# A change to a kernel

A Trainium2 kernel in raw Bass. Each change is traced through the code before it is run; then its result is given, and at the end why.

## The kernel

This version passes the check below. Parts that the changes do not touch are left out, as marked.

~~~python
from contextlib import ExitStack
import concourse.bass as bass
from concourse import mybir
ALU = mybir.AluOpType
ACT = mybir.ActivationFunctionType
AX = mybir.AxisListType
F32 = mybir.dt.float32
F32R = mybir.dt.float32r
U32 = mybir.dt.uint32
P = 128
BLK = 512
TPB = BLK // P
EPS = 1e-5
def build_kernel(nc, d, out):
    S, D = d["L0_attn_h_t"].shape[1:]
    NT = S // P
# ... lines 17 to 25 left out
    with ctx:
# ... lines 27 to 30 left out
        ps = ctx.enter_context(nc.psum_tensor("ps", [P, 8, BLK], F32))
# ... lines 32 to 143 left out
        s_const, s_zero, s_unit = sem("s_const"), sem("s_zero"), sem("s_unit")
# ... lines 145 to 147 left out
        s_a_ps, s_wah, s_wal, s_kb_ps, s_kb = sem("s_a_ps"), sem("s_wah"), sem("s_wal"), sem("s_kb_ps"), sem("s_kb")
        s_bkm = sem("s_bkm")
        s_kk_ps, s_cq_ps, s_val_ps = sem("s_kk_ps"), sem("s_cq_ps"), sem("s_val_ps")
        s_kkh, s_cqh, s_kk, s_cq, s_val, s_qcol = (sem(n) for n in ("s_kkh", "s_cqh", "s_kk", "s_cq", "s_val", "s_qcol"))
        s_g_ps, s_g, s_b_ps, s_gb, s_gbias = sem("s_g_ps"), sem("s_g"), sem("s_b_ps"), sem("s_gb"), sem("s_gbias")
        RING = NT
        CPB = NT // 2
        NBLK = H * NB
        NCHUNK = NBLK * CPB
        NG = P // C
        NW = NT // (2 * NG)
        LEAD = CPB + 2
        KLEAD = NB
        def row_pairs(n, slot):
            lin = CPB * n + slot + LEAD
            return [lin] if lin < NCHUNK else []
        def key_parts(n, slot):
            return [n + KLEAD] if slot == 0 and n + KLEAD < H * NB else []
        U = 7
        A_BANK = (4, 2)
        KB_AT = H * C1
        prob = sb("prob", [P, RING, BLK])
        part_sb = sb("part", [P, 2, NG, BLK])
        pair = sb("pair", [P, 2, BLK])
        den_sb = sb("den_sb", [P, BLK])
        den = sb("den", [P, 2, TPB])
        mx = sb("mx", [P, 2, TPB, 4])
        sums_sb = sb("u_sb", [P, 2, BLK])
        rden = sb("rden", [P, 2, TPB])
        s_aside = sem("s_aside")
        s_kps, s_kh, s_key = sem("s_kps"), sem("s_kh"), sem("s_key")
        s_mps, s_mrd, s_sel = sem("s_mps"), sem("s_mrd"), sem("s_nmx")
        s_shift = sem("s_shift")
        s_sc, s_exp, s_pv, s_sum = sem("s_sc"), sem("s_exp"), sem("s_pv"), sem("s_sum")
        s_late, s_pair = sem("s_late"), sem("s_pair")
        def begun(n):
            return 4 if n == 0 else 5 * n + 3
        def paired(n):
            return 5 * n + 9
        s_join = sem("s_join")
        s_usb, s_ops, s_rden, s_acc = sem("s_usb"), sem("s_ops"), sem("s_rden"), sem("s_acc")
        s_ones, s_densb, s_dend = sem("s_ones"), sem("s_densb"), sem("s_dend")
        s_den_ps, DEN_PS0 = s_place, 1
        JOINED = NBLK - 4
        BANK, BEFORE, holds = {}, {}, {}
        def place_item(item, bank):
            BANK[item], BEFORE[item], holds[bank] = bank, holds.get(bank), item
        turn = 0
        for x in range(2 * LEAD):
            place_item(("rows", x), 3 + x % 4)
        for n in range(NBLK):
            todo = []
            for slot in range(CPB):
                for lin in row_pairs(n, slot):
                    todo += [("rows", 2 * lin), ("rows", 2 * lin + 1)]
# ... lines 203 to 209 stand in the diff
                if (slot == 6 and n == NBLK - 3) or (slot == 3 and n == NBLK - 2):
                    todo.append(("out", n - 3))
                if slot == 1 and n == NBLK - 2:
                    todo.append(("sums", n - 2))
                if slot == 6 and 2 <= n < NBLK - 2:
                    todo.append(("sums", n - 2))
                if slot == 6 and n == NBLK - 2:
                    todo.append(("out", n - 2))
            for item in todo:
                place_item(item, 3 + turn % 4)
                turn += 1
        for item, bank in ((("sums", NBLK - 3), 4), (("out", NBLK - 3), 6), (("sums", NBLK - 2), 5), (("norm", 0), 3),
                           (("out", NBLK - 2), 5), (("sums", NBLK - 1), 6), (("norm", 1), 4), (("out", NBLK - 1), 5)):
            place_item(item, bank)
        attn.close()
        late = ctx.enter_context(ExitStack())
        def sb(name, shape, dt=F32):
            return late.enter_context(nc.sbuf_tensor(name, shape, dt))
        hT_hi = sb("hT_hi", [P, S], F32R)
        hT_lo = sb("hT_lo", [P, S], F32R)
        w_hi = [sb(f"w_hi{n}", [P, E * M1], F32R) for n in range(3)]
        with ExitStack() as over:
            w_lo = [over.enter_context(nc.sbuf_tensor(f"w_lo{n}", [P, E * M1], F32R)) for n in range(3)]
        w_raw = [sb(f"w_raw{n}", [P, E * M1]) for n in range(3)]
        cen = emb[:, :, :].rearrange("p (b t) d -> p b (t d)", b=2).rearrange("p b (h a) -> p b h a", a=A)
        prb_hT = hT[:, :, :].rearrange("p (b x) n -> p b (x n)", b=2).rearrange("p b (h a) -> p b h a", a=A)
        prb = [prb_hT[:, 0], prb_hT[:, 1], prb2[:, :, :]]
        nrm = [sb("nrm0", [P, H1, A]), hid0[:, :, :].rearrange("p x n -> p (x n)").rearrange("p (h a) -> p h a", a=A), nrm2]
        phalf = [t.rearrange("p (h a) -> p h a", a=A // 2)
                 for t in (sel[:, :, :, :].rearrange("p j k c -> p (j k c)"), up_x[:, :, :].rearrange("p j n -> p (j n)"))]
        tmax = sb("tmax", [P, 2, H1])
        tsum = sb("tsum", [P, 2, H1])
        trec = sb("trec", [P, 2, H1])
        yT, zz = w_out, w_oT
        asum = sb("asum", [P, 4, HP])
        apart = sb("apart", [P, HP, NT])
        top1 = sb("top1", [P, TPB, E])
        idx1 = sb("idx1", [P, TPB, E], U32)
        idf1 = sb("idf1", [P, 2, TPB, E])
        pd = sb("pd", [P, 2, 4, TPB])
        eq = sb("eq", [P, 4, TPB, E])
        gw = sb("gw", [P, NB, TPB, E])
        def layernorm(tag, wait_x, whole, by_scalar=NB, signals=None, first=0):
            names = ("st", "mv", "ve", "rstd", "hn", "ps", "hT", "lo") + (("nmr", "hns") if by_scalar < NB else ())
            s = signals or {n: sem(f"s_{tag}_{n}") for n in names}
            def normed(eng, b):
                if b < by_scalar:
                    eng.wait_ge(s["hn"], TPB * (first + b + 1))
                else:
                    eng.wait_ge(s["hns"], TPB * (b - by_scalar + 1))
            def on_vector_stats(dve, b):
# ... lines 261 to 263 left out
                if b >= 2:
                    dve.wait_ge(s["rstd"], first + b - 1)
                    if b - 2 >= by_scalar:
                        dve.wait_ge(s["nmr"], 2 * (b - 2 - by_scalar) + 1)
                for i in range(TPB):
                    dve.wait_ge(s["st"], TPB * (first + b) + i + 1)
                    dve.bn_aggr(mv[:, b % 2, i, :], stats[:, b % 2, i, :]).then_inc(s["mv"], 1)
            def on_gpsimd(pool, b):
                pool.wait_ge(s["mv"], TPB * (first + b + 1))
# ... lines 273 to 275 left out
                pool.wait_ge(s["ve"], first + b + 1)
                pool.tensor_tensor(rstd[:, b % 2, :], vare[:, b % 2, :], mhalf[:, :], ALU.pow).then_inc(s["rstd"], 1)
                if b >= by_scalar:
                    pool.tensor_scalar(nmr[:, b % 2, :], mv[:, b % 2, :, 0], -1.0, None, ALU.mult).then_inc(s["nmr"], 1)
                    pool.wait_ge(s["nmr"], 2 * (b - by_scalar) + 1)
                    pool.wait_ge(s["rstd"], first + b + 1)
                    pool.tensor_tensor(nmr[:, b % 2, :], nmr[:, b % 2, :], rstd[:, b % 2, :], ALU.mult).then_inc(s["nmr"], 1)
            def norm(eng, b):
                if b >= by_scalar:
                    eng.wait_ge(s["nmr"], 2 * (b - by_scalar + 1))
                else:
                    eng.wait_ge(s["rstd"], first + b + 1)
# ... lines 288 to 300 left out
            def on_scalar(act, b, bank):
                act.wait_ge(s["ps"], first + b + 1)
# ... lines 303 to 306 left out
            def on_vector_lo(dve, b, bank):
                cols = slice(b * BLK, (b + 1) * BLK)
                dve.wait_ge(s["hT"], first + b + 1)
# ... lines 310 to 344 left out
        def pieces(c):
            first, behind = c * P, (c + 1) * P
            return [(e, max(e * M1, first) - first, min((e + 1) * M1, behind) - first)
                    for e in range(E) if e * M1 < behind and (e + 1) * M1 > first]
# ... lines 349 to 354 left out
        GATE_STEPS, READ_SCORES, DIFF = 11, 2, 4
# ... lines 356 to 367 left out
        with nc.Block() as block:
# ... lines 369 to 458 left out
            def _(act):
# ... lines 460 to 496 left out
                def queries_hi(b, bank):
                    act.wait_ge(s_cq_ps, b + 1)
                    act.activation(q_rows[:, b, :], ps[:, bank, :], ACT.Identity, bias=unit[:, B_CQM:B_CQM + 1],
                                   scale=unit[:, M_CQ:M_CQ + 1]).then_inc(s_cqh, 1)
                def absorbed_hi(m):
                    act.wait_ge(s_a_ps, m + 1)
                    act.copy(wa_hi[:, 4 * m:4 * (m + 1), :], ps[:, A_BANK[m], :].rearrange("p (h c) -> p h c", h=4)).then_inc(s_wah, 1)
                def folded():
                    for m in range(2):
                        act.wait_ge(s_g_ps, m + 1)
                        act.copy(proj[:, 4 * m:4 * (m + 1), :], ps[:, BANK["folded", m], :].rearrange("p (h n) -> p h n", h=4)).then_inc(s_g, 1)
                def keys_hi(e, bank):
                    h, b = e // NB, e % NB
                    if e == 4 * NB:
                        act.wait_ge(s_kb, 4)
# ... lines 512 to 514 left out
                def sums(n):
                    act.wait_ge(s_pv, NW * (n + 1))
                    if n >= 3:
                        act.wait_ge(s_ops, n - 2)
                    act.copy(u_sb[n % 3].rearrange("r (i p) -> r i p", i=TPB),
                             ps[:, U, :].rearrange("r (p i) -> r i p", i=TPB)).then_inc(s_usb, 1)
                def sums_out(n):
                    act.wait_ge(s_ones, n + 1)
                    if n >= 1:
                        act.wait_ge(s_dend, 16 * n)
                    if n < NBLK - 1:
                        act.copy(den_sb[:, 0:P], ps[:, BANK["sums", n], 0:P]).then_inc(s_densb, 1)
                    else:
                        act.copy(den_sb[:, :].rearrange("r (i p) -> r i p", i=TPB),
                                 ps[:, BANK["sums", n], :].rearrange("r (p i) -> r i p", i=TPB)).then_inc(s_densb, 1)
                def exponential(n, t):
                    g = NT * n + t
                    act.wait_ge(s_sc, g + 1)
                    if g >= RING and t == 0:
                        act.wait_ge(s_pv, NW * (n - 1) + 1)
                        act.wait_ge(s_sum, begun(n - 1))
                    elif g >= RING and t == 2 * NG:
                        act.wait_ge(s_pv, NW * n)
                        if n < NBLK - 1:
                            act.wait_ge(s_late, 16 * n)
                        else:
                            act.wait_ge(s_pair, 2 * n - 1)
                    elif g >= RING and t == 3 * NG:
                        act.wait_ge(s_pair, 2 * n)
                    act.activation(prob[:, g % RING, :], ps[:, g % 3, :], ACT.Exp, scale=SCALE).then_inc(s_exp, 1)
                rows_T(0)
                rows_T(1)
                act.wait_ge(s_bkm, 1)
                act.wait_ge(s_bkm, 2)
                latents_hi(0, 0)
                act.wait_ge(s_zero, 3)
                weights_T(0)
                weights_T(1)
                latents_hi(1, U)
                queries_hi(0, 3)
                rows_T(2)
                absorbed_hi(0)
                rows_T(3)
                act.wait_ge(s_kb, 2)
                keys_hi(0, 3)
                keys_hi(1, 5)
                weights_T(2)
                latents_hi(2, 0)
# ... lines 563 to 572 stand in the diff
                            sums(n - 1)
                        if t == (14 if n < NBLK - 2 else 4) and n >= 2:
                            sums_out(n - 2)
                        if t == 10 and n == NBLK - 1:
                            sums_out(n - 1)
                        if t % 2 == 0 and t >= 2:
                            for e in key_parts(n, t // 2 - 1):
# ... lines 580 to 586 stand in the diff
                            ln0_act(act, 0, 3)
                ln0_act(act, 1, 4)
                sums_out(NBLK - 1)
                sums(NBLK - 1)
                act.wait_ge(s_an_ps, 1)
                act.wait_ge(s_aside, NB + 1)
                act.copy(anchors2[0:A, 0:A], ps[0:A, 0, 0:A]).then_inc(s_an, 1)
                act.copy(anchors2[A:P, A:P], ps[0:A, 0, 0:A]).then_inc(s_an, 1)
                act.activation(gate0T[:, :], ps[:, 0, AT_GATE:AT_GATE + E], ACT.Copy, scale=1.0 / S).then_inc(s_an, 1)
                act.wait_ge(s_up_ps, 1)
                act.copy(up_x[:, :, :], ps[:, 7, :].rearrange("p (j n) -> p j n", j=E // 2)).then_inc(s_upx, 1)
                ln0_act(act, 2, 3)
                def anchors_hi(m):
                    act.wait_ge(s_wa_ps, m + 1)
                    act.copy(w_a_hi[:, m * BLK:(m + 1) * BLK], ps[:, 7 - 2 * m, :]).then_inc(s_wa2, 1)
                def values1(r):
                    act.wait_ge(s_wv_ps, r + 1)
                    act.copy(w_v[:, bass.ds(8 * (r // 2) + r % 2, 4, step=2), :],
                             ps[:, V_BANK[r], :].rearrange("p (h n) -> p h n", h=4)).then_inc(s_wv, 1)
                def hidden(b):
                    act.wait_ge(s_h0_ps, b + 1)
                    if b >= 2:
                        act.wait_ge(s_y0_ps, b - 1)
                    act.activation(hid0[:, b % 2, :], ps[:, 6 + b % 2, :], ACT.Gelu, bias=sel_b[:, :]).then_inc(s_h0, 1)
                for m in range(2):
                    act.wait_ge(s_wo_ps, m + 1)
                    act.copy(w_oT[:, 4 * m:4 * (m + 1), :], ps[:, 1 + m, :].rearrange("p (h n) -> p h n", h=4)).then_inc(s_wo, 1)
                anchors_hi(0)
                anchors_hi(1)
                act.wait_ge(s_gv, 2)
                act.activation(g8[:, EXPD, :], g8[:, TOP, :], ACT.Exp, bias=g1[:, 0:1], accum_out=g1[:, 1:2]).then_inc(s_ge, 1)
                act.activation(warm[:, :], ones_row[:, 0:1], ACT.Gelu)
                ln0_act(act, 3, 4)
                act.wait_ge(s_sd_ps, 1)
                act.copy(sel_dT[:, :], ps[:, 3, 0:P]).then_inc(s_sdT, 1)
                values1(0)
                act.wait_ge(s_gb_ps, 1)
                act.copy(gb[:, :], ps[0:E, 0, AT_GB:AT_GB + P]).then_inc(s_gbc, 1)
                act.wait_ge(s_selb, 1)
                hidden(0)
                act.wait_ge(s_tw, 1)
                act.activation(sel_uT[:, :], ps[:, 2, 0:D], ACT.Copy, scale=top_w[:, :]).then_inc(s_suT, 1)
                act.wait_ge(s_b0_ps, 1)
                act.copy(bias0[:, :], ps[:, 0, AT_BIAS:AT_BIAS + D]).then_inc(s_b0, 1)
                hidden(1)
                hidden(2)
                hidden(3)
                act.activation(warm[:, :], ones_row[:, 0:1], ACT.Exp)
# ... lines 635 to 718 left out
            def _(pool):
# ... lines 720 to 767 left out
                def columns(b):
                    pool.wait_ge(s_cq, b + 1)
# ... lines 770 to 772 left out
                def add_bias(b):
                    pool.wait_ge(s_gbias, 1)
                    xb = X[:, TPB * b:TPB * (b + 1), :]
                    pool.tensor_tensor(xb, xb, g_bias[:, :].unsqueeze(1).to_broadcast([P, TPB, D]), ALU.add).then_inc(s_aside, 1)
                def spread_row(r, rows):
                    v = spread_f[r:r + rows, :, :]
# ... lines 779 to 792 left out
                def tiles(n, first, count):
                    at = (NT * n + first) % RING
                    return prob[:, at:at + count, :]
# ... lines 796 to 892 left out
            def _(dve):
# ... lines 894 to 910 left out
                def queries_lo(b, bank):
                    dve.wait_ge(s_cqh, b + 1)
                    dve.scalar_tensor_tensor(out=q_rows[:, b, :], in0=ps[:, bank, :], scalar=unit[:, B_CQ:B_CQ + 1],
                                             in1=q_rows[:, b, :].bitcast(F32), op0=ALU.add, op1=ALU.subtract).then_inc(s_cq, 1)
                def absorbed_lo(m):
                    dve.wait_ge(s_wah, m + 1)
                    heads = slice(4 * m, 4 * (m + 1))
                    dve.tensor_tensor(wa_lo[:, heads, :], ps[:, A_BANK[m], :].rearrange("p (h c) -> p h c", h=4),
                                      wa_hi[:, heads, :].bitcast(F32), ALU.subtract).then_inc(s_wal, 1)
# ... lines 920 to 925 left out
                def chunk_max(lin):
                    n, c = lin // CPB, lin % CPB
                    if lin < LEAD:
                        at = 2 * (c // TPB)
                        dve.wait_ge(s_mps, 2 * lin + 2)
                        dve.tensor_reduce(mx[:, n % 2, c % TPB, at:at + 2], ps[:, BANK["rows", 2 * lin]:BANK["rows", 2 * lin] + 2, :], AX.X,
                                          ALU.max).then_inc(s_mrd, 2)
                        return
                    for j in range(2):
                        at = 2 * (c // TPB) + j
                        dve.wait_ge(s_mps, 2 * lin + j + 1)
                        dve.tensor_reduce(mx[:, n % 2, c % TPB, at:at + 1], ps[:, BANK["rows", 2 * lin + j], :], AX.X,
                                          ALU.max).then_inc(s_mrd, 1)
                def minus_max(n):
                    dve.wait_ge(s_mrd, 2 * CPB * (n + 1))
# ... lines 941 to 951 left out
                def key_biases(m, bank):
                    heads = slice(4 * m, 4 * (m + 1))
                    dve.wait_ge(s_kb_ps, m + 1)
                    dve.tensor_scalar(kcol[:, heads], ps[:, bank, KB_AT + 4 * m:KB_AT + 4 * (m + 1)], unit[:, E_SH:E_SH + 1], None,
                                      ALU.add).then_inc(s_kb, 1)
                    dve.wait_ge(s_kb, 2 * m + 1)
                    dve.tensor_scalar(kcol_m[:, heads], kcol[:, heads], unit[:, M_KEY:M_KEY + 1], None, ALU.mult).then_inc(s_kb, 1)
                def values():
                    dve.wait_ge(s_val_ps, 1)
                    dve.tensor_tensor(val[:, :, :], ps[:, U, :].rearrange("p (t c) -> p t c", c=C),
                                      b_v[:, :].unsqueeze(1).to_broadcast([P, NT, C]), ALU.add).then_inc(s_val, 1)
# ... lines 963 to 965 left out
                        dve.reciprocal(rden[:, n % 2, :], den[:, n % 2, :]).then_inc(s_rden, 1)
                    else:
                        dve.wait_ge(s_den_ps, DEN_PS0 + 1)
                        dve.reciprocal(rden[:, n % 2, :], ps[:, BANK["sums", n], 0:TPB]).then_inc(s_rden, 1)
                def accumulate(n):
                    k = n % NB
                    dve.wait_ge(s_ops, n + 1)
                    if n < NB:
                        dve.wait_ge(s_aside, k + 1)
                    dve.wait_ge(s_rden, n + 1)
                    for i in range(TPB):
                        xt = X[:, TPB * k + i, :]
                        last = dve.scalar_tensor_tensor(out=xt, in0=ps[:, BANK["out", n], i * P:(i + 1) * P], scalar=rden[:, n % 2, i:i + 1], in1=xt,
                                                        op0=ALU.mult, op1=ALU.add)
                    last.then_inc(s_acc, 1)
                dve.memset(qr_at[:, :, :], 0.0).then_inc(s_zero, 1)
                dve.memset(w_cq[:, SH:P], 0.0)
                dve.memset(uqT[:, :, :], 0.0).then_inc(s_zero, 1)
                dve.memset(ukT[:, :, :], 0.0).then_inc(s_zero, 1)
                norm_stats(0)
                norm_stats(1)
                norm(0)
                norm_stats(2)
                norm(1)
                norm_stats(3)
                norm(2)
                dve.wait_ge(s_bkm, 1)
                dve.wait_ge(s_bkm, 2)
                latents_lo(0, 0)
                norm(3)
                latents_lo(1, U)
                queries_lo(0, 3)
                absorbed_lo(0)
                key_biases(0, 6)
                keys_lo(0, 3)
                keys_lo(1, 5)
                latents_lo(2, 0)
                chunk_max(0)
                latents_lo(3, 2)
                chunk_max(1)
                keys_lo(2, U)
                keys_lo(3, 0)
                for lin in range(2, CPB):
                    chunk_max(lin)
                    if lin == 4:
                        dve.wait_ge(s_b_ps, 1)
                        dve.wait_ge(ld_w, 16 * N_LD_W)
# ... lines 1013 to 1022 stand in the diff
                        for lin in lins:
                            chunk_max(lin)
                        for e in key_parts(n, slot - 1):
                            keys_lo(e, BANK["keys", e])
                        if slot == 1 and n < 2:
                            queries_lo(n + 2, BANK["queries", n + 2])
                        if slot == 2 and n == 0:
                            values()
                        if CPB * (n + 2) - 1 in lins:
                            minus_max(n + 1)
                        if slot == 1 and 4 <= n < NBLK - 2:
                            denominators(n - 4)
                            accumulate(n - 4)
                        if (slot == 6 and n == NBLK - 3) or (slot == 3 and n == NBLK - 2):
                            denominators(n - 3)
                            accumulate(n - 3)
                        if slot == 6 and n == NBLK - 2:
                            denominators(n - 2)
                            accumulate(n - 2)
                            ln0_stats(dve, 0)
                        if n == NBLK - 2 and slot == 7:
                            late_sums(n, 0)
                            late_sums(n, 1)
                        if n == NBLK - 1:
                            if slot == 0:
                                ln0_norm(dve, 0)
                            elif slot == 3:
                                denominators(n - 2)
                                accumulate(n - 2)
                                ln0_stats(dve, 1)
                            elif slot == 5:
                                ln0_norm(dve, 1)
                            elif slot == 7:
                                denominators(n - 1)
                                accumulate(n - 1)
                                ln0_stats(dve, 2)
                ln0_norm(dve, 2)
                denominators(NBLK - 1)
                accumulate(NBLK - 1)
                ln0_stats(dve, 3)
                dve.wait_ge(ln0["hT"], NB + 3)
                dve.tensor_reduce(hsum[:, NB:NB + 1], hsum[:, 0:NB - 1], AX.X, ALU.add).then_inc(s_pooled, 1)
                ln0_norm(dve, 3)
                dve.wait_ge(s_pool_ps, 1)
                dve.wait_ge(s_pooled, 1)
                dve.tensor_tensor(pooled[:, :], ps[:, 0, AT_POOL:AT_POOL + 1], hsum[:, NB:NB + 1], ALU.add).then_inc(s_pooled, 1)
                done = [0]
                def step(ins):
# ... lines 1071 to 1166 left out
                def gate_top(b):
                    first = GATE_STEPS * b
# ... lines 1169 to 1173 left out
                    dve.wait_ge(s_d1, first + 1)
# ... lines 1175 to 1177 left out
                    dve.wait_ge(s_d1, first + READ_SCORES)
                    dve.tensor_copy(idf1[:, b % 2, :, :], idx1[:, :, :]).then_inc(s_d1, 1)
                    dve.tensor_tensor(pd[:, b % 2, 0, :], top1[:, :, 1], top1[:, :, 0], ALU.subtract).then_inc(s_d1, 1)
                def gate_weights(b):
                    first = GATE_STEPS * b
                    dve.wait_ge(s_d1, first + DIFF)
# ... lines 1184 to 1188 left out
                    dve.wait_ge(s_d1, first + 8)
# ... lines 1190 to 1192 left out
                    dve.wait_ge(s_d1, first + 10)
# ... lines 1194 to 1221 left out
                    if by_product(n):
                        dve.wait_ge(s_bp, sum(by_product(x) for x in range(n + 1)))
                        gates_of = ps[:, 4 + n % 2, :]
                    else:
                        dve.wait_ge(ld_gall[n % GR], g_count(n))
                        gates_of = g_all[:, n % GR, :]
                    if n >= 2:
                        dve.wait_ge(s_hlo, n - 1)
                    dve.tensor_tensor(hid[:, n % 2, :], gates_of, prod[:, n % 2, :], ALU.mult).then_inc(s_hid, 1)
                    if n == 0:
                        ln2_norm(dve, 3)
                    elif n == 1:
                        gate_weights(1)
                    elif n == 2:
                        gate_top(2)
                    elif n == 3:
                        ln2_lo(dve, 3, NORM_BANK[3])
                    elif n == 4:
                        gate_weights(2)
                    elif n == 6:
                        gate_top(3)
                    elif n == 7:
                        gate_weights(3)
                    elif n in (8, 10, 12):
                        gates_lo(n // 2 - 3)
                    if n % CH == 8 and n > CH or n == NS - 1:
                        o = n // CH if n == NS - 1 else n // CH - 1
                        dve.wait_ge(s_yt_ps, o + 1)
                        xb = X[:, TPB * o:TPB * (o + 1), :]
                        dve.tensor_tensor(xb, ps[:, 7, :].rearrange("p (i n) -> p i n", i=TPB), xb, ALU.add).then_inc(s_x4, 1)
            @block.tensor
            def _(pe):
                def rows_T(b):
                    pe.wait_ge(s_hn, TPB * (b + 1))
                    for i in range(TPB):
                        last = pe.transpose(ps[:, (0, 1, 2, 1)[b], i * P:(i + 1) * P], hn[:, TPB * b + i, :], ident[:, :])
                    last.then_inc(s_hT_ps, 1)
                def weights_T(j, w):
                    for h in range(H):
                        last = pe.transpose(ps[:, 4 + j, h * C1:(h + 1) * C1], w[:, h * DK:(h + 1) * DK], ident[0:C1, 0:C1])
                    last.then_inc(s_wT_ps, 1)
                def spin(count, bank):
                    for _ in range(count):
                        pe.matmul(ps[:, bank, 0:P], ident[:, :], ident[:, :], start=True, stop=True)
                def latents(b, bank):
                    pe.matmul(ps[:, bank, :], w_kk[:, :], hT[:, b, :], start=True, stop=True).then_inc(s_kk_ps, 1)
                def queries(b, bank):
                    pe.matmul(ps[:, bank, :], w_cq[:, :], hT[:, b, :], start=True, stop=True).then_inc(s_cq_ps, 1)
# ... lines 1270 to 1281 stand in the diff
                    last.then_inc(s_kb_ps, 1)
                def folded():
                    for h in range(H):
                        for j in range(NG):
                            last = pe.matmul(ps[C * j:C * (j + 1), BANK["folded", h // 4], (h % 4) * D:(h % 4 + 1) * D], uvT[:, h, 0:C],
                                             w_o[:, h, :], start=True, stop=True)
                        if h % 4 == 3:
                            last.then_inc(s_g_ps, 1)
                def chunks_read(count):
                    pe.wait_ge(s_mrd, 2 * min(count, NCHUNK))
                def keys(e, bank):
                    h, b = e // NB, e % NB
                    cols = kk[:, b * BLK:(b + 1) * BLK]
                    pe.matmul(ps[:, bank, :], wa_hi[:, h, :], cols, start=True, stop=False)
                    pe.matmul(ps[:, bank, :], wa_lo[:, h, :], cols, start=False, stop=True).then_inc(s_kps, 1)
                def half_rows(lin, j):
                    n, c = lin // CPB, lin % CPB
                    h, k = n // NB, n % NB
                    i, half = c % TPB, c // TPB
                    if n % NB == 0 and i == 0 and j == 0:
                        pe.wait_ge(s_key, NB * h + 2 * (half + 1))
                    if h == 0 and c == 0 and j == 0:
                        pe.wait_ge(s_cq, k + 1)
                    c0 = (2 * half + j) * BLK
                    pe.matmul(ps[:, BANK["rows", 2 * lin + j], :], q_rows[:, k, i * P:(i + 1) * P], key[:, h % KBUF, c0:c0 + BLK],
                              start=True, stop=True).then_inc(s_mps, 1)
                def rows(lin):
                    half_rows(lin, 0)
                    half_rows(lin, 1)
                def scores(n, t):
                    g = NT * n + t
                    if t == 0:
# ... lines 1314 to 1319 stand in the diff
                    kind, x = BEFORE[item]
                    if kind == "rows":
                        pe.wait_ge(s_mrd, x + 1)
                    elif kind == "keys":
                        pe.wait_ge(s_key, x + 1)
                    elif kind == "queries":
                        pe.wait_ge(s_cq, x + 1)
                    elif kind == "folded":
                        pe.wait_ge(s_g, x + 1)
                    elif kind == "norm":
                        pe.wait_ge(ln0["hT"], NB + x + 1)
                    elif kind == "sums":
                        pe.wait_ge(s_densb, x + 1)
                    elif kind == "out":
                        pe.wait_ge(s_acc, x + 1)
                def output(n):
                    bank_read(("out", n))
                    pe.wait_ge(s_usb, n + 1)
                    if n == 0:
                        pe.wait_ge(s_g, 2)
                    for i in range(TPB):
                        last = pe.matmul(ps[:, BANK["out", n], i * P:(i + 1) * P], u_sb[n % 3][:, i * P:(i + 1) * P], proj[:, n // NB, :],
                                         start=True, stop=True)
                    last.then_inc(s_ops, 1)
                def weighted(n, w):
                    if w == 0 and n >= 1:
                        pe.wait_ge(s_usb, n)
                    if w == 0 and n == 0:
                        pe.wait_ge(s_val, 1)
                    weigh(n, range(2 * NG * w, 2 * NG * (w + 1)))
                def weigh(n, tiles):
                    pe.wait_ge(s_exp, NT * n + tiles[-1] + 1)
                    for t in tiles:
                        x = t % NG
                        last = pe.matmul(ps[C * x:C * (x + 1), U, :], val[:, t, :], prob[:, (NT * n + t) % RING, :], start=(t < NG), stop=(t >= NT - NG))
                    if tiles[-1] % (2 * NG) == 2 * NG - 1:
                        last.then_inc(s_pv, 1)
                def totals(n):
                    if n == 0:
                        pe.wait_ge(s_const, N_CONST)
                    bank_read(("sums", n))
                    if n < JOINED:
                        pe.wait_ge(s_join, 16 * (n + 1))
                        parts = [part[n % 3][:, g, :] for g in (0, 2)]
                    else:
                        if n < NBLK - 2:
                            pe.wait_ge(s_sum, paired(n))
                        else:
# ... lines 1368 to 1374 left out
                def last_totals(g):
                    n = NBLK - 1
                    if g == 0:
                        bank_read(("sums", n))
# ... lines 1379 to 1390 left out
                spin(14, U)
                rows_T(0)
                pe.wait_ge(ld_k, 16 * N_LD_K)
                pe.wait_ge(s_zero, 2)
                pe.wait_ge(s_hT, 1)
                latents(0, 0)
                rows_T(1)
                pe.wait_ge(ld_u, 16 * N_LD_U)
                weights_T(0, uq)
                weights_T(1, uk)
                pe.wait_ge(s_hT, 2)
                latents(1, U)
                queries(0, 3)
                rows_T(2)
                pe.wait_ge(s_wT, 2)
                pe.wait_ge(s_place, 1)
                pe.wait_ge(ld_q, 16 * N_LD_Q)
                absorbed(0)
                key_biases(0, 6)
                rows_T(3)
                pe.wait_ge(s_wal, 1)
                pe.wait_ge(s_kk, 1)
                pe.wait_ge(s_cq, 1)
                keys(0, 3)
                pe.wait_ge(s_kk, 2)
                keys(1, 5)
                pe.wait_ge(ld_w, 16 * N_LD_W)
                pe.wait_ge(s_kb, 1)
                weights_T(2, uv)
                pe.wait_ge(s_hT, 3)
                latents(2, 0)
                pe.wait_ge(s_hT, 4)
                latents(3, 2)
                rows(0)
                pe.wait_ge(s_wT, 3)
                rows(1)
                pe.wait_ge(s_kk, 3)
                keys(2, U)
                pe.wait_ge(s_kk, 4)
                keys(3, 0)
                chunks_read(1)
                rows(2)
                chunks_read(2)
                rows(3)
                for h in range(H):
                    last = pe.matmul(ps[0:1, 1, 0:D], uvT[:, h, C:C1], w_o[:, h, :], start=(h == 0), stop=(h == H - 1))
                last.then_inc(s_b_ps, 1)
                chunks_read(3)
# ... lines 1439 to 1466 stand in the diff
                        for lin in row_pairs(n, slot):
                            bank_read(("rows", 2 * lin))
                            half_rows(lin, 0)
                        scores(n, 2 * slot + 1)
                        for lin in row_pairs(n, slot):
                            bank_read(("rows", 2 * lin + 1))
                            half_rows(lin, 1)
                        for e in key_parts(n, slot):
                            bank_read(("keys", e))
                            keys(e, BANK["keys", e])
# ... lines 1477 to 1490 stand in the diff
                            output(n - 3)
                        if slot == 6 and n == NBLK - 2:
# ... lines 1493 to 1498 stand in the diff
                            last_totals(0)
                            last_totals(1)
                        if slot == 1 and n >= 1:
                            weighted(n - 1, 1)
                        if slot == 1 and n >= NBLK - 2:
                            totals(n - 2)
                        if n == NBLK - 1:
                            if slot == 2:
                                output(n - 2)
                            elif slot == 4:
                                totals(n - 1)
                                bank_read(("norm", 0))
                                ln0_pe(pe, 0, 3)
                            elif slot == 7:
                                output(n - 1)
                                last_totals(2)
                                bank_read(("norm", 1))
                                ln0_pe(pe, 1, 4)
                                weigh(n, range(2 * NG, 3 * NG))
                last_totals(3)
                weigh(NBLK - 1, range(3 * NG, NT))
                pe.wait_ge(s_exp, NT * NBLK)
                pe.wait_ge(ld_l1a, 16 * N_LD_L1A)
                pe.wait_ge(ld_l0, 16 * N_LD_L0)
                last_denominators()
                output(NBLK - 1)
                pe.transpose(ps[0:A, 0, 0:A], anchor[:, :], ident[0:A, 0:A])
                pe.transpose(ps[:, 0, AT_GATE:AT_GATE + E], gate0[:, :], ident[0:E, 0:E]).then_inc(s_an_ps, 1)
                for j in range(E // 2):
                    last = pe.transpose(ps[:, 7, j * P:(j + 1) * P], up0[:, 2 * j:2 * (j + 1), :].rearrange("p e c -> p (e c)"), ident[:, :])
                last.then_inc(s_up_ps, 1)
                pe.wait_ge(ln0["hT"], NB + 1)
                ln0_pe(pe, 2, 3)
                for m in range(2):
                    for q in range(4):
                        hp = 4 * m + q
                        last = pe.transpose(ps[:, 1 + m, q * P:(q + 1) * P], w_out[:, hp * P:(hp + 1) * P], ident[:, :])
                    last.then_inc(s_wo_ps, 1)
                def anchor_weights(m):
                    if m == 0:
                        pe.wait_ge(s_upx, 1)
                    else:
                        pe.wait_ge(s_acc, NBLK)
                    for q in range(4):
                        last = pe.matmul(ps[:, 7 - 2 * m, q * P:(q + 1) * P], emb[:, 4 * m + q, :], anchors2[:, :], start=True, stop=True)
                    last.then_inc(s_wa_ps, 1)
                def value(r, q):
                    h = 8 * (r // 2) + 2 * q + r % 2
# ... lines 1547 to 1837 left out
~~~

## The check

Each version is built for the chip and then run in the instruction-level simulator with its race detector on. The run must end, and the outputs must be finite and agree with the reference within bounds. A version can fail by a data race, a semaphore race, a deadlock, NaN or inf, wrong values, a read of memory that it has not written, or a refusal by the build. The simulator fills memory that was never written with NaN and refuses most reads of bytes that still belong to an earlier tile. The race detector takes semaphore waits and drains, with what follows from them, as order. Queue order serves between TensorE's matmuls and transposes, except in the row-tile case below; on another engine it does not order a compute instruction's write after an earlier compute instruction's read, whatever the distance. It also counts as data races, when nothing orders them, two engines on one PSUM bank and 32-partition quadrant, reads included; two matmuls from different row tiles of one tiling mode into one bank and quadrant; and two Pool instructions in which different Q7 cores both read or both write the same 16 partitions, the cores being counted from each operand's start partition. A wait on an engine's compute instruction covers its earlier compute instructions. Most reads of SBUF or PSUM bytes last written under another tensor's name are refused, padding included.

## Change 1, to the kernel above

~~~diff
--- before.py
+++ after.py
@@ -203,7 +203,7 @@
                 todo += [("keys", e) for e in key_parts(n, slot)]
                 if slot == 0 and n < 2:
                     todo.append(("queries", n + 2))
-                if slot == 5 and n == 0:
+                if slot == 6 and n == 0:
                     todo += [("folded", 0), ("folded", 1)]
                 if slot == 1 and 4 <= n < NBLK - 2:
                     todo.append(("out", n - 4))
@@ -563,10 +563,10 @@
                 latents_hi(3, 2)
                 keys_hi(2, U)
                 keys_hi(3, 0)
+                queries_hi(1, 0)
+                absorbed_hi(1)
                 act.wait_ge(s_b_ps, 2)
                 act.copy(g_bias[:, :], ps[:, 1, 0:D]).then_inc(s_gbias, 1)
-                absorbed_hi(1)
-                queries_hi(1, 0)
                 for n in range(NBLK):
                     for t in range(NT):
                         if t == 4 and n >= 1:
@@ -580,7 +580,7 @@
                                 keys_hi(e, BANK["keys", e])
                         if t == 2 and n < 2:
                             queries_hi(n + 2, BANK["queries", n + 2])
-                        if t == 12 and n == 0:
+                        if t == 14 and n == 0:
                             folded()
                         exponential(n, t)
                         if n == NBLK - 1 and t == 10:
@@ -1013,10 +1013,10 @@
                         dve.tensor_tensor(g_b[:, :], ps[0:1, 1, 0:D], b_o[:, :], ALU.add).then_inc(s_gb, 1)
                 minus_max(0)
                 queries_lo(1, 0)
+                chunk_max(CPB)
                 absorbed_lo(1)
                 key_biases(1, 1)
-                for lin in range(CPB, LEAD):
-                    chunk_max(lin)
+                chunk_max(CPB + 1)
                 for n in range(NBLK):
                     for slot in range(CPB):
                         lins = row_pairs(n, slot)
@@ -1270,12 +1270,13 @@
                 def values(t):
                     return pe.matmul(ps[:, U, t * C:(t + 1) * C], hT[:, t // TPB, t % TPB * P:(t % TPB + 1) * P], w_kk[:, 0:C],
                                      start=True, stop=True)
-                def absorbed(m):
-                    for h in range(4 * m, 4 * (m + 1)):
+                def absorbed(m, first=0, count=4):
+                    for h in range(4 * m + first, 4 * m + first + count):
                         o = ps[:, A_BANK[m], (h % 4) * P:(h % 4 + 1) * P]
                         pe.matmul(o, ukT[:, h, :], uqT[:, h, :], start=True, stop=False)
                         last = pe.matmul(o, qr_at[:, h, :], place[:, :], start=False, stop=True)
-                    last.then_inc(s_a_ps, 1)
+                    if first + count == 4:
+                        last.then_inc(s_a_ps, 1)
                 def key_biases(m, bank):
                     for h in range(4 * m, 4 * (m + 1)):
                         last = pe.matmul(ps[:, bank, KB_AT + h:KB_AT + h + 1], uqT[:, h, :], ukb[:, h:h + 1], start=True, stop=True)
@@ -1314,6 +1315,13 @@
                         pe.wait_ge(s_shift, 16 * (n + 1))
                     if g >= 3:
                         pe.wait_ge(s_exp, g - 2)
+                    elif g == 0:
+                        pe.wait_ge(s_cq, 2)
+                    elif g == 1:
+                        pe.wait_ge(s_kb, 3)
+                        pe.wait_ge(s_gbias, 1)
+                    else:
+                        pe.wait_ge(s_wal, 2)
                     pe.matmul(ps[:, g % 3, :], key[:, n // NB % KBUF, t * P:(t + 1) * P], q_cols[:, n % NB, :],
                               start=True, stop=True).then_inc(s_sc, 1)
                 def bank_read(item):
@@ -1439,28 +1447,24 @@
                 rows(4)
                 chunks_read(4)
                 rows(5)
-                absorbed(1)
+                absorbed(1, 0, 1)
                 chunks_read(5)
                 rows(6)
+                absorbed(1, 1, 1)
+                chunks_read(6)
+                rows(7)
+                queries(1, 0)
+                chunks_read(7)
+                rows(8)
+                absorbed(1, 2, 2)
                 pe.wait_ge(s_gb, 1)
                 key_biases(1, 1)
                 pe.wait_ge(s_const, N_ONES)
                 pe.matmul(ps[:, 1, 0:D], ones_row[:, :], g_b[:, :], start=True, stop=True).then_inc(s_b_ps, 1)
-                chunks_read(6)
-                rows(7)
-                queries(1, 0)
-                for t in range(2 * TPB):
-                    values(t)
-                chunks_read(7)
-                rows(8)
                 chunks_read(8)
                 rows(9)
-                for t in range(2 * TPB, 3 * TPB):
+                for t in range(TPB):
                     values(t)
-                pe.wait_ge(s_kb, 3)
-                pe.wait_ge(s_gbias, 1)
-                pe.wait_ge(s_cq, 2)
-                pe.wait_ge(s_wal, 2)
                 for n in range(NBLK):
                     for slot in range(CPB):
                         scores(n, 2 * slot)
@@ -1477,14 +1481,11 @@
                         if slot == 0 and n < 2:
                             bank_read(("queries", n + 2))
                             queries(n + 2, BANK["queries", n + 2])
-                        if slot == 1 and n == 0:
-                            for t in range(3 * TPB, NT):
+                        if slot in (1, 2) and n == 0:
+                            for t in range(6 * slot - 2, 6 * slot + 4):
                                 last = values(t)
-                            last.then_inc(s_val_ps, 1)
-                        if slot == 5 and n == 0:
-                            bank_read(("folded", 0))
-                            bank_read(("folded", 1))
-                            folded()
+                            if slot == 2:
+                                last.then_inc(s_val_ps, 1)
                         if slot == 1 and 4 <= n < NBLK - 2:
                             output(n - 4)
                         if (slot == 6 and n == NBLK - 3) or (slot == 3 and n == NBLK - 2):
@@ -1493,6 +1494,10 @@
                             output(n - 2)
                         if slot == 6:
                             weighted(n, 0)
+                        if slot == 6 and n == 0:
+                            bank_read(("folded", 0))
+                            bank_read(("folded", 1))
+                            folded()
                         if slot == 6 and 2 <= n < NBLK - 2:
                             totals(n - 2)
                         if slot == 6 and n == NBLK - 1:
~~~

### Trace

1. The hunks in order.
- Placement: the two "folded" items move from slot 5 to slot 6 of block 0. This affects the rotating banks 3 to 6.
- ACT prologue: `queries_hi(1, 0)` and `absorbed_hi(1)` now stand before `act.wait_ge(s_b_ps, 2)` and the `g_bias` copy. This touches banks 0, 2, 1 and s_cqh, s_wah, s_gbias.
- ACT loop: `folded()` moves from t 12 to t 14.
- DVE prologue: `chunk_max(CPB)` moves ahead of `absorbed_lo(1)` and `key_biases(1, 1)`, and `chunk_max(CPB + 1)` follows them.
- PE `absorbed` takes `first, count`, with the s_a_ps increment only when `first + count == 4`.
- PE `scores` has new waits for g = 0, 1, 2.
- PE prologue: absorbed(1) is split in three, rows(7), queries(1) and rows(8) come earlier, fewer values are computed early, and four waits are removed.
- PE loop: values run in slots 1 and 2, and folded follows `weighted` in slot 6.

2. Sizes. The printed uses (two `weighted` calls per block, t == 3 * NG near the end, four input blocks) fit NT = 16, CPB = 8, NG = 4, NB = 4, LEAD = 10, NBLK = 32. Prologue rows(even) use banks 3 and 4, and rows(odd) use banks 5 and 6.

3. Placement of folded. In block 0, slot 0 places rows, rows, keys and queries (turns 0 to 3). Slots 1 to 5 place two rows each (turns 4 to 13). Slot 6 places rows at 14 and 15, then folded at 16 and 17, which are banks 3 and 4. Their predecessors are turns 12 and 13, the rows of lin 15. `bank_read` waits s_mrd for items 30 and 31, which DVE increments while handling slot 5. PE issues rows before folded in slot 6, as the list does.
ACT folded at t 14 needs s_g_ps 2. PE gets there after scores(0, 13) and `weighted(0, 0)`, which needs s_exp 8 and s_val 1. ACT has issued exponentials 0 to 13 by then, so no cycle arises.

4. Split of absorbed(1). Heads are 4, then 5, then 6 and 7, at column blocks 0, 1, 2, 3 of bank 2. Each head has an adjacent start=True and start=False pair, so no other first matmul clears the bits between them. The increment conditions give 0+1, 1+1, 2+2 = 4, so s_a_ps reaches 2 exactly once. Bank 2 was last read by latents(3), and PE waited s_kk 4 earlier.

5. Does the PE prologue deadlock? rows(7) follows chunks_read(6). queries(1, 0) overwrites bank 0, last read by keys 3; rows(4) waits s_key 4, which covers it. rows(8) has n = 1, c = 0, so it waits `s_cq` >= 2. The chain is queries(1), then ACT `queries_hi(1, 0)`, now directly after keys_hi(3), then DVE minus_max(0) and queries_lo(1, 0). minus_max(0) needs s_mrd 16, hence rows(7), which is already issued. The chain closes.
DVE chunk_max(8) then needs s_mps 18 from rows(8). absorbed_lo(1) needs s_wah 2, from `absorbed_hi(1)` on s_a_ps 2, and PE issues that work after rows(8). s_gb comes from DVE at lin 4. rows(9) needs s_mrd 16. No wait points backwards.

6. What ordered the bank 1 accesses, now that ACT is reordered? PE issues
`key_biases(1, 1)` (increments s_kb_ps to 2), then `pe.wait_ge(s_const, N_ONES)`, then
`pe.matmul(ps[:, 1, 0:D], ones_row[:, :], g_b[:, :], start=True, stop=True).then_inc(s_b_ps, 1)`.
DVE reads the same bank: `dve.wait_ge(s_kb_ps, m + 1)` and `dve.tensor_scalar(kcol[:, heads], ps[:, bank, KB_AT + 4 * m:KB_AT + 4 * (m + 1)], ...)` with bank = 1. ACT reads it too: `act.copy(g_bias[:, :], ps[:, 1, 0:D])`.
Before the change ACT ran wait s_b_ps 2, copy g_bias, absorbed_hi(1). DVE's `absorbed_lo` wait on s_wah 2 therefore covered both the ones-row matmul and ACT's bank 1 copy before the DVE bank 1 read.

7. Is there a substitute in the new version? absorbed_hi(1) now precedes the s_b_ps wait, so s_wah 2 implies only absorbed(1) on PE. DVE's preceding chunk_max(8) implies only rows(8). s_kb_ps 2 implies only the biases matmul, one data instruction before the ones matmul. chunk_max(9), whose s_mps wait would cover the ones matmul, comes after the DVE read. The unprinted minus_max body cannot help: it runs before queries_lo(1, 0), on which rows(8) depends, and the ones matmul is behind rows(8).
In the other direction, PE waits between the two matmuls only on s_const N_ONES, a constants count. The next PE wait on s_kb 3 is in `scores` g = 1, after the matmul. ACT waits only for s_b_ps 2 before its copy.

8. Do the different columns save it? No. PE writes columns 0:D and DVE reads columns from KB_AT, but both cover all 128 partitions of bank 1. The Trainium skill's PSUM page states that two engines on one bank and quadrant collide whatever the columns, reads against reads included. So PE ones matmul against DVE bias read is unordered, and ACT g_bias copy against DVE bias read is unordered as well. The missing edge does not depend on timing.

9. Remaining places. scores g = 0 writes bank 0 after s_cq 2. g = 1 writes bank 1 after s_kb 3, the increment of the PSUM-reading tensor_scalar, and after s_gbias. g = 2 writes bank 2 after s_wal 2. These replace the removed waits properly.

10. Values: t 0..3 early, then slot 1 gives 4..9 and slot 2 gives 10..15, all sixteen. The last increments s_val_ps, DVE reads bank 7 in its slot 2, and `weighted(0, 0)` waits s_val 1. This closes cleanly. The bank's previous keys 2 data was read before s_key 4.

11. Weighing. Progress, arithmetic and values look intact. The fault is on bank 1: moving absorbed_hi(1) ahead of the s_b_ps wait removed the only transitive order between DVE's key-bias read and both the ones-row matmul and ACT's copy. The race detector should report a PSUM bank conflict in the prologue, ahead of any output comparison.

Verdict before the run: it fails with a data race (chance of passing: 4 in 100).

### Result

The version failed with a data race.

~~~text
PsumBankConflict: PSUM bank conflict (core 0): DVE READ(ps) and the earlier PE WRITE(ps) both use PSUM bank 1, partitions 0-31, and nothing orders them: the earlier instruction is PE instruction #119 and engine DVE is only synchronized with PE instructions through #118.
Prior Instruction I-6193 :  PE Matmult wait:S[s_const]>=16 out=[dt.float32@ps_set+512:[[4096, 128], [1, 128]]] in=[dt.float32@g_b_set:[[128, 1], [1, 128]], dt.float32@ones_row_set:[[128, 1], [1, 128]]] start_tensor_calc=True stop_tensor_calc=True tile_size=(32, 128) tile_position=(0, 0)  update:S[s_b_ps]++1
Current Instruction I-3710 : DVE TensorScalarPtr wait:S[s_kb_ps]>=2 out=[dt.float32@kcol_set+4:[[8, 128], [1, 4]]] in=[dt.float32@ps_set+780:[[4096, 128], [1, 4]], dt.float32@unit_set:[[8, 128], [1, 1]]] op0=AluOpType.add reverse0=False op1=AluOpType.bypass reverse1=False apply_transpose=False is_tensor_scalar_addr=False is_scalar_tensor_tensor=False is_tensor_tensor_scan=False negate_second_output=False  update:S[s_kb]++1
Prior Instruction Traceback:
  File 
~~~

## Trying a fix

Steps 6 and 7 found this: DVE's `s_kb_ps` >= 2 read of bank 1 reaches only PE #118, the ones-row matmul being #119. A repair must also order ACT's copy; waiting for `s_gbias` supplies both edges and keeps the new ACT order. The message's traceback is cut.

~~~diff
--- before.py
+++ after.py
@@ -1016,4 +1016,5 @@
                 chunk_max(CPB)
                 absorbed_lo(1)
+                dve.wait_ge(s_gbias, 1)
                 key_biases(1, 1)
                 chunk_max(CPB + 1)
~~~

`s_gbias` reaches 1 after ACT's copy, which waited for the ones-row matmul, so neither can meet DVE's bias read. No cycle arises: that matmul needs `s_gb` from DVE at lin 4, and ACT needs `s_a_ps` 2, issued after rows(8); both lie before the new wait. `scores` g = 1 still protects bank 1 afterwards. The remaining risk is a second fault in left-out lines, hidden by this early stop. Chance of passing: 88 in 100.

The patched version passed the check.

The run confirms that DVE's wait on `s_gbias` orders the key-bias read after both other bank 1 accesses and brings no deadlock; the patched version was not run on a chip. It cures the fault and leaves every hunk of the change in place. It gives up the freedom of DVE's key-bias read, and of `chunk_max(CPB + 1)` behind it, to go ahead of ACT's copy. No hunk was tested alone.

## Why change 1 failed

The deciding rule is that accesses by two engines to one bank and quadrant, with nothing to order them, conflict whatever the columns; the check states it, and so does the PSUM page of the Trainium skill. Before the change, besides the path of step 6, `chunk_max(7)` waited for `rows(7)`, issued after the ones-row matmul, and `queries_lo(1, 0)` waited for s_cqh 2, raised after ACT's copy. The change cut these too.

The page reports `PSUM_COLLISION` and mostly wrong read data on trn2 when such accesses overlap, so a chip is exposed. Whether they overlap here on a chip was not tested.

The trace in hindsight. Step 11 is false where it says that moving `absorbed_hi(1)` removed the only transitive order: in the old kernel DVE's waits in `chunk_max(7)` (for the matmul) and `queries_lo(1, 0)` (for the matmul and the copy) gave it too, and the moves of `rows(7)`, `queries(1, 0)` and `queries_hi(1, 0)` cut those. Steps 6 and 7 decided the case and hold, and step 8 rightly set the disjoint columns aside. Step 2 inferred its sizes, since some of the lines that set them are left out, and step 7 argued around the unprinted part of the `minus_max` body; the failing run shows that nothing there ordered the matmul. The second pair, ACT's g_bias copy against the same DVE read, is unordered by the printed code but not named by the message; the patched version orders it through s_gbias. The failing run did not test the closings of steps 3, 9 and 10; the patched version passes with those parts as they were.

To carry over. When instructions on an engine's queue are reordered, list what each semaphore wait on another engine had implied about the instructions and waits that were moved or passed over. Then recheck every access that relied on it. For PSUM, do so per bank and quadrant, for reads and writes alike, even where the columns are disjoint.
